# A change to a kernel

A Trainium2 kernel in Tile. Each change is traced through the code before it is run; then its result is given, and at the end why.

## The inputs

The reference program's inputs, by name, type and shape:

~~~text
L0_attn_x: float32 [8, 512, 128]
L0_attn_Wq: float32 [128, 128]
L0_attn_Wk: float32 [128, 128]
L0_attn_Wv: float32 [128, 1024]
L0_attn_Wo: float32 [1024, 128]
L0_ffn_w_gate: float32 [128, 8]
L0_ffn_c_fc: float32 [8, 128, 384]
L0_ffn_c_proj: float32 [8, 192, 128]
L1_attn_Wq: float32 [128, 128]
L1_attn_Wk: float32 [128, 128]
L1_attn_Wv: float32 [128, 128]
L1_attn_Wb: float32 [4, 128]
L1_attn_Wdec: float32 [4, 128]
L1_attn_Wmix: float32 [4, 128]
L1_attn_mix_bias: float32 [4]
L1_attn_wq_conv: float32 [128, 4]
L1_attn_wk_conv: float32 [128, 4]
L1_attn_wv_conv: float32 [128, 4]
L1_attn_onorm_w: float32 [32]
L1_attn_Wo: float32 [128, 128]
L1_ffn_wqkv: float32 [2, 128, 1536]
L1_ffn_q_scale: float32 [2, 64]
L1_ffn_k_scale: float32 [2, 64]
L1_ffn_wo: float32 [2, 512, 128]
L1_ffn_ln_g: float32 [2, 128]
L1_ffn_ln_b: float32 [2, 128]
L1_ffn_w1: float32 [2, 128, 682]
L1_ffn_b1: float32 [2, 682]
L1_ffn_w2: float32 [2, 341, 128]
L1_ffn_b2: float32 [2, 128]
~~~

## The kernel

This version passes the check below. Parts that the changes do not touch are left out, as marked.

~~~python
from contextlib import ExitStack
import numpy as np
import concourse.bass as bass
import concourse.tile as tile
# ... lines 5 to 10 stand in the diff
AX = mybir.AxisListType
PSUM = bass.MemoryType.PSUM
DRAM = bass.MemoryType.DRAM
P = 128
B, T, D = 8, 512, 128
N = B * T
NT = N // P
TPB = T // P
NEG = -1.0e30
def bc(ap, axis, n):
    u = ap.unsqueeze(axis)
    shape = list(u.shape)
    shape[axis] = n
    return u.to_broadcast(shape)
def strided(ap, dims):
    return bass.AP(tensor=ap.tensor, offset=ap.offset, ap=[list(ap.ap[0])] + [list(d) for d in dims])
class Consts:
    def __init__(self, nc, pool):
        self.ident = pool.tile([P, P], F32, name="ident")
        make_identity(nc, self.ident)
        self.ones = pool.tile([P, P], F32, name="ones")
        nc.vector.memset(self.ones, 1.0)
def rsqrt(nc, pool, v, tag):
    r = pool.tile(list(v.shape), F32, name=f"rsq_{tag}", tag=f"rsq{len(v.shape)}")
    h = pool.tile(list(v.shape), F32, name=f"rsh_{tag}", tag=f"rsh{len(v.shape)}")
    nc.scalar.activation(r, v, AF.Sqrt)
    nc.vector.reciprocal(r, r)
    nc.vector.tensor_tensor(h, r, r, ALU.mult)
    nc.vector.tensor_tensor(h, h, v, ALU.mult)
    nc.vector.tensor_scalar(h, h, -0.5, 1.5, ALU.mult, ALU.add)
    nc.vector.tensor_tensor(v, r, h, ALU.mult)
def layernorm_tokens(nc, pool, src, dst, tiles, tag):
    n = len(tiles)
    t0 = tiles[0]
    st = pool.tile([P, n, nc.vector.BN_STATS_DIM], F32, name=f"lnst_{tag}", tag="lnst")
    mv = pool.tile([P, n, 2], F32, name=f"lnmv_{tag}", tag="lnmv")
    for k, t in enumerate(tiles):
        nc.vector.bn_stats(st[:, k, :], src[:, t, :])
        nc.vector.bn_aggr(mv[:, k, :], st[:, k, :])
    rs = pool.tile([P, n], F32, name=f"lnrs_{tag}", tag="lnrs")
    nc.vector.tensor_scalar(rs, mv[:, :, 1], 1e-5, None, ALU.add)
    rsqrt(nc, pool, rs, tag)
    for k, t in enumerate(tiles):
        nc.vector.tensor_scalar(dst[:, t, :], src[:, t, :], mv[:, k, 0:1], rs[:, k : k + 1], ALU.subtract, ALU.mult)
def moe_route(nc, pool, psum, cst, xn, xnT, w_gate, tab):
# ... lines 56 to 63 left out
    mx = pool.tile([P, NT], F32, name="r_mx")
# ... lines 65 to 68 left out
    sm = pool.tile([P, NT], F32, name="r_sm")
# ... lines 70 to 92 left out
    before = pool.tile([P, P], F32, name="before")
# ... lines 94 to 102 left out
    cnt = pool.tile([P, NT, E], F32, name="r_cnt")
    nc.vector.tensor_copy(cnt, cnt_ps)
    inc = pool.tile([P, NT, E], F32, name="r_inc")
    for e in range(E):
        nc.vector.tensor_tensor_scan(inc[:, :, e], cst.ones[:, 0:NT], cnt[:, :, e], 0.0, ALU.mult, ALU.add)
    pos = pool.tile([P, NT, E], F32, name="r_pos")
    nc.vector.tensor_tensor(pos, inc, cnt, ALU.subtract)
    nc.vector.tensor_tensor(pos, pos, pre_ps, ALU.add)
    valid = pool.tile([P, NT, E], F32, name="r_valid")
    nc.vector.tensor_scalar(valid, pos, float(CAP), None, ALU.is_lt)
# ... lines 113 to 117 left out
    nc.vector.tensor_tensor(pos, pos, bc(base, 1, NT), ALU.add)
    wts, gidx = [], []
    for k in range(2):
        nc.vector.tensor_scalar(msk, rank, float(k), None, ALU.is_equal)
        wk = pool.tile([P, NT], F32, name=f"r_w{k}")
        sl = pool.tile([P, NT], F32, name=f"r_slot{k}")
        vl = pool.tile([P, NT], F32, name=f"r_vl{k}")
        for src, dst in ((p, wk), (pos, sl), (valid, vl)):
            nc.vector.tensor_tensor(tmp, msk, src, ALU.mult)
            nc.vector.tensor_reduce(dst, tmp, AX.X, ALU.add)
        off = pool.tile([P, NT], F32, name=f"r_off{k}")
        nc.vector.tensor_scalar(off, vl, -65536.0, 65536.0, ALU.mult, ALU.add)
        nc.vector.tensor_tensor(off, off, sl, ALU.add)
        si = pool.tile([P, NT], I32, name=f"r_si{k}")
        nc.vector.tensor_copy(si, off)
        nc.vector.tensor_tensor(sl, sl, vl, ALU.mult)
        gi = pool.tile([P, NT], I32, name=f"r_gi{k}")
        nc.vector.tensor_copy(gi, sl)
        wts.append(wk)
        gidx.append(gi)
        for t in range(NT):
            nc.gpsimd.indirect_dma_start(
                out=tab[:],
                out_offset=bass.IndirectOffsetOnAxis(ap=si[:, t : t + 1], axis=0),
                in_=xn[:, t, :],
                in_offset=None,
                bounds_check=E * CAP - 1,
# ... lines 145 to 152 stand in the diff
        tp = psum.tile([P, 4, P], F32, name=f"xe_ps{e}", tag="w")
        for t in range(4):
            nc.tensor.transpose(tp[:, t, :], xe[:, t, :], cst.ident)
        xeT = pool.tile([P, 512], F32, name=f"xeT{e}", tag="xeT")
        nc.scalar.copy(xeT, tp.rearrange("p t d -> p (t d)"))
# ... lines 158 to 176 stand in the diff
def moe_combine(nc, pool, tab2, wts, gidx, gate, groups):
    for q in groups:
        for t in range(4 * q, 4 * q + 4):
            gs = []
            for k in range(2):
                g = pool.tile([P, P], F32, name=f"g{k}_{t}", tag=f"g{k}")
                nc.gpsimd.indirect_dma_start(
                    out=g,
                    out_offset=None,
                    in_=tab2[:],
                    in_offset=bass.IndirectOffsetOnAxis(ap=gidx[k][:, t : t + 1], axis=0),
                )
                gs.append(g)
            nc.vector.tensor_scalar(gate[:, t, :], gs[0], wts[0][:, t : t + 1], None, ALU.mult)
            nc.vector.scalar_tensor_tensor(
                gate[:, t, :], gs[1], wts[1][:, t : t + 1], gate[:, t, :], ALU.mult, ALU.add
            )
# ... lines 194 to 218 stand in the diff
            out=self.mask[:, 384:512],
            in_=self.mask[:, 384:512],
            compare_op=ALU.is_ge,
            fill=NEG,
            base=0,
# ... lines 224 to 301 stand in the diff
                    self.mask[:, 512 - w : 512],
                    1.0,
# ... lines 304 to 347 stand in the diff
            cT = self.cx.tile([P, 8, P], F32, name=f"cT{b}_{t}", tag="cT", bufs=2)
            for hf in range(2):
                ps = psum.tile([P, 4, P], F32, name=f"cT_ps{b}_{t}_{hf}", tag="w")
                for c4 in range(4):
                    cc = 4 * hf + c4
                    nc.tensor.transpose(ps[:, c4, :], ctx[:, t, cc * P : (cc + 1) * P], cst.ident)
                nc.scalar.copy(cT[:, 4 * hf : 4 * hf + 4, :], ps)
            for cc in range(8):
# ... lines 356 to 385 stand in the diff
        wp = ctx.enter_context(tc.tile_pool(name="l0w", bufs=1))
# ... lines 387 to 396 stand in the diff
        tab2 = dram.tile([4096, D], F32, name="tab2")
        for k in range(8):
# ... lines 399 to 431 stand in the diff
        self.w = wp.tile([P, 4, 392], F32, name="d_w")
        small = wp.tile([8, P], F32, name="d_small")
        nc.sync.dma_start(out=small[0:4, :], in_=a["L1_attn_Wb"])
        nc.sync.dma_start(out=small[4:8, :], in_=a["L1_attn_Wmix"])
        ps = psum.tile([P, 4, P], F32, name="dw_ps", tag="w")
        nc.tensor.transpose(ps[:, 0, 0:8], small, cst.ident[0:8, 0:8])
        nc.vector.tensor_copy(self.w[:, 3, 384:392], ps[:, 0, 0:8])
        wdec = wp.tile([4, P], F32, name="d_wdec")
        nc.sync.dma_start(out=wdec, in_=a["L1_attn_Wdec"])
        ps = psum.tile([P, 4, P], F32, name="dd_ps", tag="w")
        nc.tensor.transpose(ps[:, 0, 0:4], wdec, cst.ident[0:4, 0:4])
        self.wdec = wp.tile([P, 4, 32], F32, name="d_wdecT")
        nc.vector.tensor_copy(self.wdec, bc(ps[:, 0, 0:4], 2, 32))
        self.mixb = wp.tile([1, 4], F32, name="d_mixb")
        nc.sync.dma_start(out=self.mixb, in_=a["L1_attn_mix_bias"])
        for k, nm in enumerate("qkv"):
            nat = wp.tile([P, P], F32, name=f"d_nat{nm}", tag="d_nat", bufs=2)
            nc.sync.dma_start(out=nat, in_=a[f"L1_attn_W{nm}"])
            cw = wp.tile([P, 4], F32, name=f"d_cw{nm}", tag="d_cw", bufs=2)
            nc.sync.dma_start(out=cw, in_=a[f"L1_attn_w{nm}_conv"])
            ps = psum.tile([P, 4, P], F32, name=f"dw_ps{nm}", tag="w")
            for j in range(4):
                sc = wp.tile([P, P], F32, name=f"d_sc{nm}{j}", tag="d_sc", bufs=2)
                nc.vector.tensor_scalar(sc, nat, cw[:, j : j + 1], None, ALU.mult)
                nc.tensor.transpose(ps[:, j, :], sc, cst.ident)
            nc.vector.tensor_copy(self.w[:, :, k * P : (k + 1) * P], ps)
        nat = wp.tile([P, P], F32, name="d_nato", tag="d_nat", bufs=2)
        nc.sync.dma_start(out=nat, in_=a["L1_attn_Wo"])
        on = wp.tile([P, 1], F32, name="d_on")
        for h in range(4):
            nc.sync.dma_start(out=on[32 * h : 32 * h + 32, :], in_=a["L1_attn_onorm_w"])
        ps = psum.tile([P, 4, P], F32, name="dwo_ps", tag="w")
        nc.tensor.transpose(ps[:, 0, :], nat, cst.ident)
        self.wo = wp.tile([P, P], F32, name="d_wo")
        nc.vector.tensor_scalar(self.wo, ps[:, 0, :], on, None, ALU.mult)
        self.strict = wp.tile([P, 32], F32, name="d_strict")
        self.incl = wp.tile([P, 32], F32, name="d_incl")
        self.block = wp.tile([P, P], F32, name="d_block")
        nc.gpsimd.memset(self.strict, -1.0)
        nc.gpsimd.memset(self.incl, 1.0)
        nc.gpsimd.memset(self.block, 0.0)
        for c in range(4):
            q = slice(32 * c, 32 * c + 32)
# ... lines 475 to 485 left out
    def group(self, tc, xp, g, s1T):
        nc, cst = self.nc, self.cst
        with ExitStack() as ctx:
            gp = ctx.enter_context(tc.tile_pool(name=f"dg{g}", bufs=1))
# ... lines 490 to 494 left out
    def _prepare(self, tc, ctx, xp, g):
        nc, cst, gp = self.nc, self.cst, self.gp
        sp = ctx.enter_context(tc.tile_pool(name=f"ds{g}", bufs=2))
        psum = ctx.enter_context(tc.tile_pool(name=f"dp{g}", bufs=3, space=PSUM))
# ... lines 499 to 502 left out
        vb = gp.tile([P, 4, 4, P], F32, name=f"d_vb{g}")
# ... lines 504 to 508 left out
        for bl in range(4):
# ... lines 510 to 533 left out
            gps = psum.tile([P, T], F32, name=f"d_gps{b}", tag="w")
            nc.tensor.matmul(
                gps, lhsT=self.wdec.rearrange("p h r -> p (h r)"), rhs=xp[:, b, 3 : 3 + T], start=True, stop=True
# ... lines 537 to 558 left out
        for bl in range(4):
            b = 4 * g + bl
            four = slice(4 * bl, 4 * bl + 4)
            qk = qkv[:, four, 0:256].rearrange("p t (h d) -> p t h d", d=32)
# ... lines 563 to 576 left out
        for dst, lt, rt, mask in ((A, kbT, kT, self.strict), (A2T, kT, qT, self.incl)):
            banks = [psa.tile([P, 16, 32], F32, name=f"d_aps{g}_{h}", tag="a") for h in range(4)]
            for bl in range(4):
                for t in range(4):
                    for c in range(4):
                        cols = slice(t * P + 32 * c, t * P + 32 * c + 32)
                        for h in range(4):
                            rows = slice(32 * h, 32 * h + 32)
# ... lines 585 to 608 left out
        TT = gp.tile([P, 64, 32], F32, name=f"d_TT{g}", tag="TT")
# ... lines 610 to 613 left out
    def _scan(self, tc, ctx, g, s1T):
        nc, cst, gp = self.nc, self.cst, self.gp
        qkv, bm, ema, vb, qT, kbT, TT, A2T = self.t
# ... lines 617 to 620 left out
        sp = ctx.enter_context(tc.tile_pool(name=f"dz{g}", bufs=2))
# ... lines 622 to 635 left out
        ms = sp.tile([P, 4, 16], F32, name=f"d_ms{g}", bufs=1)
        for t in range(4):
            O = ps2.tile([P, 4, P], F32, name=f"d_O{g}_{t}", tag="O")
            for c in range(4):
                r = slice(32 * c, 32 * c + 32)
                cols = slice(t * P + 32 * c, t * P + 32 * c + 32)
# ... lines 642 to 654 left out
                nc.scalar.copy(U[r], U_ps[r])
# ... lines 656 to 664 left out
                for b in range(4):
                    nc.tensor.matmul(O[r, b, :], lhsT=qT[:, b, cols], rhs=S[:, b, :], start=True, stop=False)
                    for h in range(4):
                        hd = slice(32 * h, 32 * h + 32)
# ... lines 669 to 672 left out
                nc.vector.tensor_tensor(S, S_ps, bc(self.block, 1, 4), ALU.mult)
            dl = sp.tile([P, 4, P], F32, name=f"d_dl{g}_{t}", tag="dl")
            nc.vector.tensor_tensor(dl, ema[:, :, t, :], O, ALU.subtract)
            d4 = dl.rearrange("p b (h d) -> p b h d", d=32)
            nc.vector.tensor_tensor(d4, d4, bc(mix[:, :, t, 4:8], 3, 32), ALU.mult)
            nc.vector.tensor_tensor(o_all[:, t], O, dl, ALU.add)
            sq = sp.tile([P, 4, P], F32, name=f"d_osq{g}_{t}", tag="osq")
            nc.scalar.activation(sq, o_all[:, t], AF.Square)
            nc.vector.tensor_reduce(
                ms[:, t, :], sq.rearrange("p b (h d) -> p (b h) d", d=32), AX.X, ALU.add
            )
        nc.vector.tensor_scalar(ms, ms, 1.0 / 32, 1e-5, ALU.mult, ALU.add)
        rsqrt(nc, sp, ms, f"dm{g}")
        o4 = o_all.rearrange("p t b (h d) -> p t (b h) d", d=32)
        nc.vector.tensor_tensor(o4, o4, bc(ms, 3, 32), ALU.mult)
        for b in range(4):
            ps = ps2.tile([P, T], F32, name=f"d_oT{g}_{b}", tag="R")
            for t in range(4):
                nc.tensor.transpose(ps[:, t * P : (t + 1) * P], o_all[:, t, b, :], cst.ident)
            oT = sp.tile([P, T], F32, name=f"d_oTs{g}_{b}", tag="oT")
            nc.scalar.copy(oT, ps)
# ... lines 694 to 712 stand in the diff
        with tc.tile_pool(name="dwps", bufs=4, space=PSUM) as psum:
            dl = Delta(nc, wp, psum, cst, a)
        for g in range(2):
            dl.group(tc, xp, g, s1T)
HID = 341
HCH = ((0, P), (P, P), (2 * P, HID - 2 * P))
def rotary_tables():
    half = np.arange(0, 64, 2, dtype=np.float32)
# ... lines 721 to 724 left out
    scale = ((half.astype(np.float64) + 25.6) / 89.6)[None, :] ** ((t - T // 2) / 32.0)[:, None].astype(np.float64)
    scale = np.concatenate([scale, scale], axis=-1)
# ... lines 727 to 729 left out
    return np.stack([cos * scale, sin * scale, cos / scale, sin / scale]).astype(np.float32)
class Ffn:
    def __init__(self, nc, ctx, tc, cst, a):
        self.nc, self.cst, self.a = nc, cst, a
        self.cp = ctx.enter_context(tc.tile_pool(name="fc", bufs=1))
        self.wp = ctx.enter_context(tc.tile_pool(name="fw", bufs=1))
        self.bp = ctx.enter_context(tc.tile_pool(name="fb", bufs=2))
        self.sp = ctx.enter_context(tc.tile_pool(name="fs", bufs=2))
        self.tp = ctx.enter_context(tc.tile_pool(name="ft", bufs=4))
        self.psum = ctx.enter_context(tc.tile_pool(name="fps", bufs=2, space=PSUM))
        self.pss = ctx.enter_context(tc.tile_pool(name="fpss", bufs=3, space=PSUM))
        self.psp = ctx.enter_context(tc.tile_pool(name="fpsp", bufs=2, space=PSUM))
        self.pso = ctx.enter_context(tc.tile_pool(name="fpso", bufs=1, space=PSUM))
        self.rot = self.cp.tile([P, 4, 4, 64], F32, name="f_rot")
        nc.sync.dma_start(out=self.rot, in_=a["rotary"].rearrange("k (t p) d -> p k t d", p=P))
        self.band = self.cp.tile([P, 192], F32, name="f_band")
        nc.gpsimd.memset(self.band, 0.0)
        nc.gpsimd.affine_select(
            out=self.band, in_=self.band, compare_op=ALU.is_ge, fill=NEG, base=0, pattern=[[1, 192]],
            channel_multiplier=-1,
        )
        nc.gpsimd.affine_select(
            out=self.band, in_=self.band, compare_op=ALU.is_ge, fill=NEG, base=64, pattern=[[-1, 192]],
            channel_multiplier=1,
        )
        self.mean = self.cp.tile([P, P], F32, name="f_mean")
        nc.vector.memset(self.mean, 1.0 / D)
    def weights(self, l):
        nc, a, wp, cst = self.nc, self.a, self.wp, self.cst
# ... lines 759 to 766 left out
        for k, (c0, n) in enumerate(HCH):
# ... lines 768 to 773 left out
        cols = wp.tile([P, 3], F32, name=f"f_cols{l}", tag="cols")
        for k, nm in enumerate(("ln_g", "ln_b", "b2")):
            nc.scalar.dma_start(out=cols[:, k : k + 1], in_=a[f"L1_ffn_{nm}"][l])
        self.lg, lb, self.b2 = cols[:, 0:1], cols[:, 1:2], cols[:, 2:3]
        for hf in range(2):
# ... lines 779 to 784 left out
        qk = wp.tile([1, P], F32, name=f"f_qk{l}", tag="qk")
        nc.sync.dma_start(out=qk[:, 0:64], in_=a["L1_ffn_q_scale"][l])
        nc.sync.dma_start(out=qk[:, 64:128], in_=a["L1_ffn_k_scale"][l])
        ps = self.psum.tile([P, P], F32, name=f"f_qkps{l}", tag="w")
        nc.tensor.matmul(ps, lhsT=cst.ones[0:1, :], rhs=qk, start=True, stop=True)
        self.tab = wp.tile([P, 4, 4, 64], F32, name=f"f_tab{l}", tag="tab")
# ... lines 791 to 801 left out
    def add_residual(self, y, b, ps, bias=None):
        nc = self.nc
        for rows, c in ((slice(0, 64), 0), (slice(64, 128), 1)):
# ... lines 805 to 809 left out
    def attention(self, y, l):
        self.proj = {}
        self._project(y, l, 0)
        steps = [(b, t) for b in range(B) for t in range(4)]
        pend = self._scores(l, *steps[0])
        for k, (b, t) in enumerate(steps):
            if t == 1 and b + 1 < B:
                self._project(y, l, b + 1)
            cur = pend
# ... lines 819 to 821 left out
    def _project(self, y, l, b):
        nc, cst = self.nc, self.cst
# ... lines 824 to 828 left out
        for t in range(4):
            h = y[:, b, t * P : (t + 1) * P]
            for m, dst in enumerate((q, k)):
# ... lines 832 to 837 left out
                rc = self.sp.tile([P, 8, 64], F32, name=f"f_rc{u}_{t}_{m}", tag="rc")
# ... lines 839 to 867 left out
    def _scores(self, l, b, t):
        nc = self.nc
        u = f"{l}_{b}"
        _, rq, qT, kT = self.proj[b]
        c0 = 64 if t == 0 else 0
        keys = slice(t * P - 64 + c0, (t + 1) * P)
        mx = self.tp.tile([P, 8], F32, name=f"f_mx{u}_{t}", tag="mx")
        sm = self.tp.tile([P, 8], F32, name=f"f_sm{u}_{t}", tag="sm")
        pr = self.sp.tile([P, 8, 192], F32, name=f"f_pr{u}_{t}", tag="pr")
        for pp in range(2):
            for s in range(2):
                sps = self.pss.tile([P, 2, 192], F32, name=f"f_s{u}_{t}_{pp}_{s}", tag="s")
                rows = slice(64 * s, 64 * s + 64)
# ... lines 881 to 889 left out
                for k2 in range(2):
                    hd = 2 * (2 * pp + k2) + s
                    nc.vector.tensor_tensor_reduce(
# ... lines 893 to 899 left out
                        accum_out=mx[:, hd : hd + 1],
# ... lines 901 to 903 left out
        for hd in range(8):
            nc.scalar.activation(
# ... lines 906 to 908 left out
                scale=rq[:, t, hd : hd + 1],
                bias=nb[:, hd : hd + 1],
                accum_out=sm[:, hd : hd + 1],
            )
        return pr, sm
    def _values(self, y, l, b, t, scored):
        nc, cst = self.nc, self.cst
        u = f"{l}_{b}"
        v = self.proj[b][0]
        pr, sm = scored
# ... lines 919 to 922 left out
        ops = self.pso.tile([P, 8, 64], F32, name=f"f_o{u}_{t}", tag="o")
        for hf in range(2):
# ... lines 925 to 927 left out
            pt = self.sp.tile([P, 4, P], F32, name=f"f_pt{u}_{t}_{hf}", tag="pt")
# ... lines 929 to 935 left out
            for i in range(4):
                hd = 4 * hf + i
                cols = slice(64 * hd, 64 * hd + 64)
# ... lines 939 to 945 left out
        ps = self.psum.tile([P, 4, P], F32, name=f"f_otp{u}_{t}", tag="w")
        of = o.rearrange("p h d -> p (h d)")
# ... lines 948 to 955 left out
    def feed_forward(self, y, l):
        nc, cst = self.nc, self.cst
# ... lines 958 to 960 left out
        for b in range(B):
            h = y[:, b, 0:T]
            mps = self.psum.tile([P, T], F32, name=f"f_mps{l}_{b}", tag="w")
# ... lines 964 to 973 left out
        nc.vector.tensor_scalar(rs, vps, 1e-5, None, ALU.add)
        rsqrt(nc, self.tp, rs, f"fv{l}")
        for b in range(B):
            rps = self.psum.tile([P, T], F32, name=f"f_rps{l}_{b}", tag="w")
            for t in range(4):
                k = 4 * b + t
                nc.tensor.matmul(
                    rps[:, t * P : (t + 1) * P],
                    lhsT=rs[:, k : k + 1].to_broadcast([P, P]),
                    rhs=cst.ident,
# ... lines 984 to 988 left out
            ms = []
            for k, (c0, n) in enumerate(HCH):
                gps = self.pss.tile([P, T], F32, name=f"f_g{l}_{b}_{k}", tag="s")
                nc.tensor.matmul(gps[0:n], lhsT=self.w1[:, HID + c0 : HID + c0 + n], rhs=hn, start=True, stop=True)
                gl = self.sp.tile([P, T], F32, name=f"f_gl{l}_{b}_{k}", tag="pp")
                nc.scalar.activation(gl[0:n], gps[0:n], AF.Gelu, bias=self.b1[0:n, 3 + k : 4 + k])
                aps = self.psp.tile([P, T], F32, name=f"f_a{l}_{b}_{k}", tag="p")
                nc.tensor.matmul(aps[0:n], lhsT=self.w1[:, c0 : c0 + n], rhs=hn, start=True, stop=True)
                m = self.sp.tile([P, T], F32, name=f"f_m{l}_{b}_{k}", tag=("rc", "rs", "pt")[k])
                nc.vector.scalar_tensor_tensor(
                    m[0:n], aps[0:n], self.b1[0:n, k : k + 1], gl[0:n], ALU.add, ALU.mult
                )
                ms.append(m)
            ps = self.psum.tile([P, T], F32, name=f"f_w2ps{l}_{b}", tag="w")
            for k, (c0, n) in enumerate(HCH):
                nc.tensor.matmul(ps, lhsT=self.w2[0:n, k, :], rhs=ms[k][0:n], start=(k == 0), stop=(k == 2))
            self.add_residual(y, b, ps, self.b2)
def skew(nc, xp, y):
    nc.gpsimd.memset(y[64:128, :, 0:1], 0.0)
    nc.gpsimd.memset(y[0:64, :, T : T + 1], 0.0)
    for b in range(B):
        nc.vector.tensor_copy(y[0:64, b, 0:T], xp[0:64, b, 3 : 3 + T])
        nc.scalar.copy(y[64:128, b, 1 : T + 1], xp[64:128, b, 3 : 3 + T])
def layer1_ffn(nc, tc, cst, a, y):
    with ExitStack() as ctx:
        f = Ffn(nc, ctx, tc, cst, a)
        for l in range(2):
# ... lines 1016 to 1022 stand in the diff
        for b in range(B):
            g = pool.tile([P, T + 1], F32, name=f"fin_g{b}", tag="g")
            nc.scalar.activation(g, y[:, b, :], AF.Silu)
            for rows, c in ((slice(0, 64), 0), (slice(64, 128), 1)):
                nc.vector.tensor_tensor(s1T[rows, b, :], s1T[rows, b, :], g[rows, c : c + T], ALU.mult)
            ps = psum.tile([P, 4, P], F32, name=f"fin_ps{b}", tag="w")
# ... lines 1029 to 1060 stand in the diff
    "L0_attn_Wk",
    "L0_attn_Wv",
    "L0_attn_Wo",
    "L0_ffn_w_gate",
    "L0_ffn_c_fc",
    "L0_ffn_c_proj",
    "L1_attn_Wq",
    "L1_attn_Wk",
    "L1_attn_Wv",
# ... lines 1070 to 1089 left out
_COLUMNS = {
# ... lines 1091 to 1094 left out
    "L1_ffn_ln_g": (2, D, 1),
    "L1_ffn_ln_b": (2, D, 1),
    "L1_ffn_b1": (2, 2 * HID, 1),
    "L1_ffn_b2": (2, D, 1),
}
def kernel(**inputs):
# ... lines 1101 to 1108 left out
    arrays, aps = {}, {}
    for name, v in data.items():
        arrays[f"in_{name}_dram"] = v
        aps[name] = nc.dram_tensor(f"in_{name}_dram", v.shape, mybir.dt.from_np(v.dtype), kind="ExternalInput").ap()
# ... lines 1113 to 1117 left out
~~~

## The check

Each version is built for the chip and then run in the instruction-level simulator with its race detector on. The run must end, and the outputs must be finite and agree with the reference within bounds. A version can fail by a data race, a semaphore race, a deadlock, NaN or inf, wrong values, a read of memory that it has not written, or a refusal by the build. The simulator fills memory that was never written with NaN and refuses most reads of bytes that still belong to an earlier tile. Tile gives a tile its slot at its first write; tiles of one tag take their slots in the order in which the code first writes them, while other ready work may be reordered; a deadlock over slots is found when the kernel is built.

## Change 1, to the kernel above

~~~diff
--- before.py
+++ after.py
@@ -5,6 +5,8 @@
 from concourse import mybir
 from concourse.masks import make_identity
 F32 = mybir.dt.float32
+F32R = mybir.dt.float32r
+BF16 = mybir.dt.bfloat16
 I32 = mybir.dt.int32
 AF = mybir.ActivationFunctionType
 ALU = mybir.AluOpType
@@ -145,8 +147,14 @@
                 oob_is_err=False,
             )
     return wts, gidx
-def moe_experts(nc, pool, psum, cst, tab, tab2, cfc, cp0, cp1, experts):
+def moe_experts(nc, pool, psum, cst, tab, tab2, c_fc, c_proj, experts):
     for e in experts:
+        cfc = pool.tile([P, 384], F32, name=f"cfc{e}", tag="cfc", bufs=2)
+        nc.sync.dma_start(out=cfc, in_=c_fc[e])
+        cp0 = pool.tile([P, P], F32, name=f"cp0_{e}", tag="cp0", bufs=2)
+        nc.sync.dma_start(out=cp0, in_=c_proj[e, 0:P, :])
+        cp1 = pool.tile([64, P], F32, name=f"cp1_{e}", tag="cp1", bufs=2)
+        nc.sync.dma_start(out=cp1, in_=c_proj[e, P:192, :])
         rows = slice(e * 512, (e + 1) * 512)
         xe = pool.tile([P, 4, P], F32, name=f"xe{e}", tag="xe")
         nc.sync.dma_start(out=xe, in_=tab[rows, :].rearrange("(t p) d -> p t d", p=P))
@@ -158,19 +166,19 @@
         ms = []
         for c0, n in ((0, P), (P, 64)):
             aps = psum.tile([P, 512], F32, name=f"ea{e}_{c0}", tag="w")
-            nc.tensor.matmul(aps[:n], lhsT=cfc[:, e, c0 : c0 + n], rhs=xeT, start=True, stop=True)
+            nc.tensor.matmul(aps[:n], lhsT=cfc[:, c0 : c0 + n], rhs=xeT, start=True, stop=True)
             sa = pool.tile([P, 512], F32, name=f"esa{e}_{c0}", tag="esa")
             nc.scalar.activation(sa[:n], aps[:n], AF.Silu)
             gps = psum.tile([P, 512], F32, name=f"eg{e}_{c0}", tag="w")
-            nc.tensor.matmul(gps[:n], lhsT=cfc[:, e, 192 + c0 : 192 + c0 + n], rhs=xeT, start=True, stop=True)
+            nc.tensor.matmul(gps[:n], lhsT=cfc[:, 192 + c0 : 192 + c0 + n], rhs=xeT, start=True, stop=True)
             m = pool.tile([P, 512], F32, name=f"em{e}_{c0}", tag=f"em{c0}")
             nc.vector.tensor_tensor(m[:n], gps[:n], sa[:n], ALU.mult)
             ms.append(m)
         ops = psum.tile([P, 4, P], F32, name=f"eo{e}", tag="w")
         for t in range(4):
             cols = slice(t * P, (t + 1) * P)
-            nc.tensor.matmul(ops[:, t, :], lhsT=ms[0][:, cols], rhs=cp0[:, e, :], start=True, stop=False)
-            nc.tensor.matmul(ops[:, t, :], lhsT=ms[1][:64, cols], rhs=cp1[:, e, :], start=False, stop=True)
+            nc.tensor.matmul(ops[:, t, :], lhsT=ms[0][:, cols], rhs=cp0, start=True, stop=False)
+            nc.tensor.matmul(ops[:, t, :], lhsT=ms[1][:64, cols], rhs=cp1, start=False, stop=True)
         oe = pool.tile([P, 4, P], F32, name=f"oe{e}", tag="oe")
         nc.vector.tensor_copy(oe, ops)
         nc.scalar.dma_start(out=tab2[rows, :].rearrange("(t p) d -> p t d", p=P), in_=oe)
@@ -194,25 +202,15 @@
         g4 = gate[:, 4 * q : 4 * q + 4, :]
         nc.scalar.activation(g4, g4, AF.Silu)
 class Attn0:
-    def __init__(self, nc, ctx, tc, cst, wpool, Wq, Wk, Wv, Wo):
+    def __init__(self, nc, ctx, tc, cst, wpool, dram, Wq, Wk, Wv, Wo):
         self.nc, self.cst = nc, cst
-        self.wq = wpool.tile([P, 4, 4, 32], F32, name="wq0")
-        self.wk = wpool.tile([P, 4, 4, 32], F32, name="wk0")
+        self.wqk = wpool.tile([P, 2, P], F32, name="wqk0")
+        nc.sync.dma_start(out=self.wqk[:, 0, :], in_=Wq)
+        nc.sync.dma_start(out=self.wqk[:, 1, :], in_=Wk)
         self.wv = wpool.tile([P, 1024], F32, name="wv0")
         self.wo = wpool.tile([P, 8, P], F32, name="wo0")
-        for w, src, nm in ((self.wq, Wq, "q"), (self.wk, Wk, "k")):
-            raw = wpool.tile([P, P], F32, name=f"wraw_{nm}", tag="wraw")
-            nc.sync.dma_start(out=raw, in_=src)
-            nc.vector.memset(w, 0.0)
-            nc.vector.tensor_copy(
-                w.rearrange("p g i k -> p (g i) k")[:, :, 0:8], raw.rearrange("p (h k) -> p h k", k=8)
-            )
         nc.scalar.dma_start(out=self.wv, in_=Wv)
         nc.scalar.dma_start(out=self.wo, in_=Wo.rearrange("(c p) d -> p c d", p=P))
-        krow = wpool.tile([P, 4, 32], F32, name="krowT")
-        nc.vector.memset(krow, 0.0)
-        nc.vector.memset(krow[:, :, 8:9], 1.0)
-        self.krowT = krow
         self.mask = wpool.tile([P, 512], F32, name="mask0")
         nc.gpsimd.memset(self.mask, 0.0)
         nc.gpsimd.affine_select(
@@ -224,78 +222,79 @@
             pattern=[[-1, P]],
             channel_multiplier=1,
         )
-        self.maskT = wpool.tile([P, P], F32, name="maskT0")
-        nc.gpsimd.memset(self.maskT, 0.0)
+        maskT = wpool.tile([P, P], F32, name="maskT0")
+        nc.gpsimd.memset(maskT, 0.0)
         nc.gpsimd.affine_select(
-            out=self.maskT,
-            in_=self.maskT,
+            out=maskT,
+            in_=maskT,
             compare_op=ALU.is_ge,
             fill=NEG,
             base=0,
             pattern=[[1, P]],
             channel_multiplier=-1,
         )
-        self.maxes = []
-        for k in range(2):
-            m = wpool.tile([P, 4, P], F32, name=f"maxes{k}")
-            nc.gpsimd.memset(m, 0.0)
-            self.maxes.append(m)
-        self.vp = ctx.enter_context(tc.tile_pool(name="a0v", bufs=1))
-        self.qk = ctx.enter_context(tc.tile_pool(name="a0qk", bufs=2))
+        self.maskT = wpool.tile([P, P], BF16, name="maskT0b")
+        nc.vector.tensor_copy(self.maskT, maskT)
+        self.identb = wpool.tile([P, P], BF16, name="ident0b")
+        nc.vector.tensor_copy(self.identb, cst.ident)
+        self.QS, self.KS, self.qk_d, self.m_d = [], [], [], []
+        for n in range(2):
+            self.QS.append(wpool.tile([P, 4, T], F32R, name=f"QS{n}"))
+            self.KS.append(wpool.tile([P, 4, T], F32R, name=f"KS{n}"))
+            nc.gpsimd.memset(self.KS[n].bitcast(F32), 1.0)
+            self.qk_d.append(dram.tile([4, P, T], F32, name=f"qk_d{n}"))
+            self.m_d.append(dram.tile([2, 16, T], F32, name=f"m_d{n}"))
+        self.vp = ctx.enter_context(tc.tile_pool(name="a0v", bufs=2))
+        self.qk = ctx.enter_context(tc.tile_pool(name="a0qk", bufs=1))
         self.pt = ctx.enter_context(tc.tile_pool(name="a0pt", bufs=2))
         self.cx = ctx.enter_context(tc.tile_pool(name="a0cx", bufs=1))
         self.sm = ctx.enter_context(tc.tile_pool(name="a0sm", bufs=4))
-        self.pss = ctx.enter_context(tc.tile_pool(name="a0pss", bufs=4, space=PSUM))
-        self.psc = ctx.enter_context(tc.tile_pool(name="a0psc", bufs=2, space=PSUM))
-    def start(self, psum):
+        self.pss = ctx.enter_context(tc.tile_pool(name="a0pss", bufs=5, space=PSUM))
+        self.psc = ctx.enter_context(tc.tile_pool(name="a0psc", bufs=1, space=PSUM))
+    def values(self, psum, xnT, b, hf):
         nc = self.nc
-        kps = psum.tile([P, P], F32, name="krow_ps", tag="w")
-        nc.tensor.transpose(kps, self.krowT.rearrange("p i k -> p (i k)"), self.cst.ident)
-        self.krow = self.sm.tile([P, 1], F32, name="krow", bufs=1)
-        nc.vector.tensor_copy(self.krow, kps[:, 0:1])
-    def values(self, psum, xnT, b):
-        nc = self.nc
-        vb = self.vp.tile([P, 4, 16, 65], F32, name=f"vb{b}", tag="vb")
+        vb = self.vp.tile([P, 4, 8, 65], F32, name=f"vb{b}_{hf}", tag="vb")
         nc.gpsimd.memset(vb[:, :, :, 64:65], 1.0)
         for t in range(4):
-            for hf in range(2):
-                ps = psum.tile([P, 512], F32, name=f"v_ps{b}_{t}_{hf}", tag="w")
-                nc.tensor.matmul(
-                    ps,
-                    lhsT=xnT[:, b * T + t * P : b * T + (t + 1) * P],
-                    rhs=self.wv[:, hf * 512 : (hf + 1) * 512],
-                    start=True,
-                    stop=True,
-                )
-                nc.scalar.copy(
-                    vb[:, t, 8 * hf : 8 * hf + 8, 0:64], ps.rearrange("p (h d) -> p h d", d=64)
-                )
+            ps = psum.tile([P, 512], F32, name=f"v_ps{b}_{t}_{hf}", tag="w")
+            nc.tensor.matmul(
+                ps,
+                lhsT=xnT[:, b * T + t * P : b * T + (t + 1) * P],
+                rhs=self.wv[:, hf * 512 : (hf + 1) * 512],
+                start=True,
+                stop=True,
+            )
+            nc.scalar.copy(vb[:, t, :, 0:64], ps.rearrange("p (h d) -> p h d", d=64))
         return vb
-    def queries(self, psum, xnT, b, g):
-        nc, cst = self.nc, self.cst
-        tok = slice(b * T, (b + 1) * T)
-        qps = psum.tile([P, 512], F32, name=f"q_ps{b}_{g}", tag="w")
-        nc.tensor.matmul(
-            qps, lhsT=self.wq[:, g].rearrange("p i k -> p (i k)"), rhs=xnT[:, tok], start=True, stop=True
-        )
-        q1 = self.qk.tile([P, 512], F32, name=f"q1_{b}_{g}", tag="q1")
-        nc.scalar.copy(q1, qps)
-        kps = psum.tile([P, 512], F32, name=f"k_ps{b}_{g}", tag="w")
-        nc.tensor.matmul(
-            kps, lhsT=self.wk[:, g].rearrange("p i k -> p (i k)"), rhs=xnT[:, tok], start=True, stop=True
-        )
-        k1 = self.qk.tile([P, 512], F32, name=f"k1_{b}_{g}", tag="k1")
-        nc.scalar.activation(k1, kps, AF.Identity, bias=self.krow)
-        mxs = self.maxes[g % 2]
+    def stack(self, psum, xnT, b):
+        nc = self.nc
+        n = b % 2
+        hl = self.qk.tile([P, 4, T], F32R, name=f"hl{b}", tag="hl")
+        for m in range(2):
+            ps = psum.tile([P, T], F32, name=f"qk_ps{b}_{m}", tag="w")
+            nc.tensor.matmul(ps, lhsT=self.wqk[:, m, :], rhs=xnT[:, b * T : (b + 1) * T], start=True, stop=True)
+            nc.scalar.copy(hl[:, 2 * m, :], ps)
+            nc.vector.tensor_tensor(hl[:, 2 * m + 1, :], ps, hl[:, 2 * m, :], ALU.subtract)
+        nc.sync.dma_start(out=self.qk_d[n].rearrange("s p t -> p s t"), in_=hl.bitcast(F32))
+        for dst, parts in ((self.QS[n], (0, 0, 1)), (self.KS[n], (2, 3, 2))):
+            for r, s in enumerate(parts):
+                src = self.qk_d[n][s].rearrange("(g i d) t -> i d g t", i=4, d=8)
+                for i in range(4):
+                    r0 = 32 * i + 8 * r
+                    nc.sync.dma_start(out=dst[r0 : r0 + 8].bitcast(F32), in_=src[i])
+    def maxima(self, b, g, mxs):
+        nc = self.nc
+        q, k = self.QS[b % 2], self.KS[b % 2]
         for qb in range(4):
             w = (qb + 1) * P
             for i in range(4):
-                rows = slice(32 * i, 32 * i + 32)
+                rows = slice(32 * i, 32 * i + 24)
                 s = self.pss.tile([P, 512], F32, name=f"s{b}_{g}_{qb}_{i}", tag="s")
                 nc.tensor.matmul(
-                    s[:, 0:w], lhsT=q1[rows, qb * P : (qb + 1) * P], rhs=k1[rows, 0:w], start=True, stop=True
+                    s[:, 0:w], lhsT=q[rows, g, qb * P : (qb + 1) * P], rhs=k[rows, g, 0:w], start=True, stop=True
                 )
                 jk = self.sm.tile([P, 512], F32, name=f"jk{b}_{g}_{qb}_{i}", tag="jk", bufs=2)
+                h = 4 * g + i
                 nc.vector.tensor_tensor_reduce(
                     jk[:, 0:w],
                     s[:, 0:w],
@@ -304,44 +303,71 @@
                     -3.0e38,
                     ALU.add,
                     ALU.max,
-                    accum_out=mxs[:, qb, 32 * i + 8 : 32 * i + 9],
+                    accum_out=mxs[:, qb, h : h + 1],
                 )
-        mps = psum.tile([P, 512], F32, name=f"m_ps{b}_{g}", tag="w")
+    def place_maxima(self, psum, b, mxs):
+        nc, cst = self.nc, self.cst
+        n = b % 2
+        ps = psum.tile([16, T], F32, name=f"m_ps{b}", tag="w")
         for qb in range(4):
-            nc.tensor.transpose(mps[:, qb * P : (qb + 1) * P], mxs[:, qb, :], cst.ident)
-        q2 = self.qk.tile([P, 512], F32, name=f"q2_{b}_{g}", tag="q2")
-        nc.vector.tensor_tensor(q2, q1, mps, ALU.subtract)
-        return k1, q2
-    def probs(self, b, h, k1, q2):
+            nc.tensor.transpose(ps[:, qb * P : (qb + 1) * P], mxs[:, qb, :], cst.ident)
+        mh = self.qk.tile([16, 2, T], F32R, name=f"mh{b}", tag="mh")
+        nc.scalar.activation(mh[:, 0, :], ps, AF.Copy, scale=-1.0)
+        nc.vector.scalar_tensor_tensor(mh[:, 1, :], ps, -1.0, mh[:, 0, :], ALU.mult, ALU.subtract)
+        nc.sync.dma_start(out=self.m_d[n].rearrange("s h t -> h s t"), in_=mh.bitcast(F32))
+        src = self.m_d[n].rearrange("s (g i) t -> i s g t", i=4)
+        for i in range(4):
+            r0 = 32 * i + 24
+            nc.sync.dma_start(out=self.QS[n][r0 : r0 + 2].bitcast(F32), in_=src[i])
+    PTC = (0, 512, 1024, 896)
+    @staticmethod
+    def head(hp, e):
+        return 8 * (hp // 4) + hp % 4 + 4 * e
+    def probs(self, b, hp):
         nc = self.nc
-        i = h % 4
-        rows = slice(32 * i, 32 * i + 32)
-        pt = self.pt.tile([P, 4, 512], F32, name=f"pt{b}_{h}", tag="pt")
-        for j in range(4):
+        q, k = self.QS[b % 2], self.KS[b % 2]
+        pt = self.pt.tile([P, 2, 1280], F32, name=f"pt{b}_{hp}", tag="pt")
+        sc = float(8.0**-0.5)
+        def block(s, c0, e, j):
+            h = self.head(hp, e)
+            g, i = h // 4, h % 4
+            rows = slice(32 * i, 32 * i + 26)
             w = 512 - j * P
-            s = self.pss.tile([P, 512], F32, name=f"st{b}_{h}_{j}", tag="s")
             nc.tensor.matmul(
-                s[:, 0:w], lhsT=k1[rows, j * P : (j + 1) * P], rhs=q2[rows, j * P : 512], start=True, stop=True
-            )
-            nc.vector.tensor_tensor(s[:, 0:P], s[:, 0:P], self.maskT, ALU.add)
-            nc.scalar.activation(pt[:, j, j * P : 512], s[:, 0:w], AF.Exp, scale=float(8.0**-0.5))
+                s[:, c0 : c0 + w], lhsT=k[rows, g, j * P : (j + 1) * P], rhs=q[rows, g, j * P : T],
+                start=True, stop=False,
+            )
+            nc.tensor.matmul(s[:, c0 : c0 + P], lhsT=self.identb, rhs=self.maskT, start=False, stop=True)
+        for e in range(2):
+            for n, js in enumerate(((0,), (1, 3))):
+                s = self.pss.tile([P, 512], F32, name=f"st{b}_{hp}_{e}_{n}", tag="s")
+                for j in js:
+                    block(s, self.PTC[j] - 512 * n, e, j)
+                nc.scalar.activation(pt[:, e, 512 * n : 512 * n + 512], s, AF.Exp, scale=sc)
+        s = self.pss.tile([P, 2, 256], F32, name=f"st{b}_{hp}_2", tag="s")
+        for e in range(2):
+            block(s.rearrange("p e q -> p (e q)"), 256 * e, e, 2)
+        nc.scalar.activation(pt[:, :, 1024:1280], s, AF.Exp, scale=sc)
         return pt
-    def weigh(self, b, h, pt, vb, ctx):
+    def weigh(self, b, hp, pt, vb, ctx):
         nc = self.nc
-        c = self.psc.tile([P, 4, 65], F32, name=f"c{b}_{h}", tag="c")
-        for qb in range(4):
-            for j in range(qb + 1):
-                nc.tensor.matmul(
-                    c[:, qb, :],
-                    lhsT=pt[:, j, qb * P : (qb + 1) * P],
-                    rhs=vb[:, j, h, :],
-                    start=(j == 0),
-                    stop=(j == qb),
-                )
-        rc = self.sm.tile([P, 4], F32, name=f"rc{b}_{h}", tag="rc")
-        nc.vector.reciprocal(rc, c[:, :, 64])
-        nc.vector.tensor_tensor(ctx[:, :, h * 64 : (h + 1) * 64], c[:, :, 0:64], bc(rc, 2, 64), ALU.mult)
-    def project(self, psum, b, ctx, s_all):
+        for e in range(2):
+            h = self.head(hp, e)
+            c = self.psc.tile([P, 4, 65], F32, name=f"c{b}_{h}", tag="c")
+            for qb in range(4):
+                for j in range(qb + 1):
+                    c0 = self.PTC[j] + (qb - j) * P
+                    nc.tensor.matmul(
+                        c[:, qb, :],
+                        lhsT=pt[:, e, c0 : c0 + P],
+                        rhs=vb[:, j, h % 8, :],
+                        start=(j == 0),
+                        stop=(j == qb),
+                    )
+            rc = self.sm.tile([P, 4], F32, name=f"rc{b}_{h}", tag="rc")
+            nc.vector.reciprocal(rc, c[:, :, 64])
+            nc.vector.tensor_tensor(ctx[:, :, h * 64 : (h + 1) * 64], c[:, :, 0:64], bc(rc, 2, 64), ALU.mult)
+    def project(self, psum, b, ctx):
         nc, cst = self.nc, self.cst
         sps = self.psc.tile([P, 4, P], F32, name=f"so_ps{b}", tag="c")
         for t in range(4):
@@ -356,30 +382,44 @@
                 nc.tensor.matmul(
                     sps[:, t, :], lhsT=cT[:, cc, :], rhs=self.wo[:, cc, :], start=(cc == 0), stop=(cc == 7)
                 )
-        nc.vector.tensor_copy(s_all[:, 4 * b : 4 * b + 4, :], sps)
-    def run(self, psum, xnT, s_all, between):
-        groups = [(b, g) for b in range(B) for g in range(4)]
-        kq = self.queries(psum, xnT, 0, 0)
-        pt = self.probs(0, 0, *kq)
-        for n, (b, g) in enumerate(groups):
-            if g == 0:
-                vb = self.values(psum, xnT, b)
+        s = self.cx.tile([P, 4, P], F32, name=f"s0_{b}", tag="s0", bufs=3)
+        nc.vector.tensor_copy(s, sps)
+        return s
+    def run(self, psum, xnT, after):
+        def mx(b):
+            return self.sm.tile([P, 4, 16], F32, name=f"mxs{b}", tag="mxs", bufs=2)
+        self.stack(psum, xnT, 0)
+        mxs = mx(0)
+        for g in range(4):
+            self.maxima(0, g, mxs)
+        self.place_maxima(psum, 0, mxs)
+        vb = [self.values(psum, xnT, 0, 0), None]
+        steps = [(b, hp) for b in range(B) for hp in range(8)]
+        pt = self.probs(0, 0)
+        for n, (b, hp) in enumerate(steps):
+            if hp == 0:
                 ctx = self.cx.tile([P, 4, 1024], F32, name=f"ctx{b}", tag="ctx")
-            nxt = groups[n + 1] if n + 1 < len(groups) else None
-            for i in range(4):
-                cur = pt
-                if i == 1 and nxt:
-                    kq2 = self.queries(psum, xnT, *nxt)
-                if i < 3:
-                    pt = self.probs(b, 4 * g + i + 1, *kq)
-                elif nxt:
-                    kq = kq2
-                    pt = self.probs(nxt[0], 4 * nxt[1], *kq)
-                self.weigh(b, 4 * g + i, cur, vb, ctx)
-            if g == 3:
-                self.project(psum, b, ctx, s_all)
-                between(b)
-def layer0(nc, tc, cst, a, x, dram):
+                if b + 1 < B:
+                    self.stack(psum, xnT, b + 1)
+                    mxs = mx(b + 1)
+            cur = pt
+            if n + 1 < len(steps):
+                pt = self.probs(*steps[n + 1])
+            if b + 1 < B:
+                if hp in (1, 2, 4, 5):
+                    self.maxima(b + 1, (1, 2, 4, 5).index(hp), mxs)
+                if hp == 6:
+                    self.place_maxima(psum, b + 1, mxs)
+            if hp == 2:
+                vb[1] = self.values(psum, xnT, b, 1)
+            if hp == 6 and b + 1 < B:
+                nxt = self.values(psum, xnT, b + 1, 0)
+            self.weigh(b, hp, cur, vb[hp // 4], ctx)
+            if hp == 7:
+                s = self.project(psum, b, ctx)
+                vb = [nxt, None]
+                after(b, s)
+def layer0(nc, tc, cst, a, xin, x1, dram):
     with ExitStack() as ctx:
         big = ctx.enter_context(tc.tile_pool(name="l0big", bufs=1))
         psum = ctx.enter_context(tc.tile_pool(name="l0ps", bufs=2, space=PSUM))
@@ -387,10 +427,9 @@
         rp = ctx.enter_context(tc.tile_pool(name="l0r", bufs=1))
         lp = ctx.enter_context(tc.tile_pool(name="l0ln", bufs=2))
         ep = ctx.enter_context(tc.tile_pool(name="l0e", bufs=1))
-        gp = ctx.enter_context(tc.tile_pool(name="l0g", bufs=4))
+        gp = ctx.enter_context(tc.tile_pool(name="l0g", bufs=2))
         xn = big.tile([P, NT, D], F32, name="xn0")
         xnT = big.tile([P, N], F32, name="xnT0")
-        s_all = big.tile([P, NT, D], F32, name="s0")
         zero = wp.tile([P, 512], F32, name="zero")
         nc.gpsimd.memset(zero, 0.0)
         tab = dram.tile([4096, D], F32, name="tab")
@@ -399,33 +438,36 @@
             nc.gpsimd.dma_start(
                 out=tab[k * 512 : (k + 1) * 512, :].rearrange("(p t) d -> p (t d)", p=P), in_=zero
             )
-        at = Attn0(nc, ctx, tc, cst, wp, a["L0_attn_Wq"], a["L0_attn_Wk"], a["L0_attn_Wv"], a["L0_attn_Wo"])
-        cfc = wp.tile([P, 8, 384], F32, name="cfc")
-        nc.scalar.dma_start(out=cfc, in_=a["L0_ffn_c_fc"].rearrange("e d f -> d e f"))
-        cp0 = wp.tile([P, 8, P], F32, name="cp0")
-        nc.scalar.dma_start(out=cp0, in_=a["L0_ffn_c_proj"][:, 0:P, :].rearrange("e f d -> f e d"))
-        cp1 = wp.tile([64, 8, P], F32, name="cp1")
-        nc.scalar.dma_start(out=cp1, in_=a["L0_ffn_c_proj"][:, P:192, :].rearrange("e f d -> f e d"))
-        at.start(psum)
-        for q in range(4):
-            layernorm_tokens(nc, lp, x, xn, list(range(8 * q, 8 * q + 8)), f"a{q}")
         for q in range(8):
+            xt = lp.tile([P, 4, D], F32, name=f"x0_{q}", tag="x0")
+            nc.sync.dma_start(out=xt, in_=xin[q * T : (q + 1) * T, :].rearrange("(t p) d -> p t d", p=P))
+            layernorm_tokens(nc, lp, xt, xn[:, 4 * q : 4 * q + 4, :], list(range(4)), f"a{q}")
             ps = psum.tile([P, 4, P], F32, name=f"xnT_ps{q}", tag="w")
             for k in range(4):
                 nc.tensor.transpose(ps[:, k, :], xn[:, 4 * q + k, :], cst.ident)
             nc.scalar.copy(xnT[:, q * 512 : (q + 1) * 512], ps.rearrange("p k d -> p (k d)"))
+        at = Attn0(
+            nc, ctx, tc, cst, wp, dram, a["L0_attn_Wq"], a["L0_attn_Wk"], a["L0_attn_Wv"], a["L0_attn_Wo"]
+        )
         wts, gidx = moe_route(nc, rp, psum, cst, xn, xnT, a["L0_ffn_w_gate"], tab)
         gate = xn
-        def between(b):
-            if b == 3:
-                moe_experts(nc, ep, psum, cst, tab, tab2, cfc, cp0, cp1, range(8))
-            if b == 5:
+        held = []
+        def after(b, s):
+            held.append((b, s))
+            if b == 0:
+                moe_experts(nc, ep, psum, cst, tab, tab2, a["L0_ffn_c_fc"], a["L0_ffn_c_proj"], range(8))
+                return
+            if b == 1:
                 moe_combine(nc, gp, tab2, wts, gidx, gate, range(8))
-        at.run(psum, xnT, s_all, between)
-        for b in range(B):
-            ts = slice(4 * b, 4 * b + 4)
-            nc.vector.tensor_tensor(s_all[:, ts, :], s_all[:, ts, :], gate[:, ts, :], ALU.mult)
-            nc.vector.tensor_tensor(x[:, ts, :], x[:, ts, :], s_all[:, ts, :], ALU.add)
+            for b, s in held:
+                xr = gp.tile([P, 4, D], F32, name=f"xr{b}", tag="xr")
+                rows = slice(b * T, (b + 1) * T)
+                nc.sync.dma_start(out=xr, in_=xin[rows, :].rearrange("(t p) d -> p t d", p=P))
+                nc.gpsimd.tensor_tensor(s, s, gate[:, 4 * b : 4 * b + 4, :], ALU.mult)
+                nc.gpsimd.tensor_tensor(xr, xr, s, ALU.add)
+                nc.sync.dma_start(out=x1[rows, :].rearrange("(t p) d -> p t d", p=P), in_=xr)
+            held.clear()
+        at.run(psum, xnT, after)
 class Delta:
     def __init__(self, nc, wp, psum, cst, a):
         self.nc, self.cst = nc, cst
@@ -694,19 +736,20 @@
             wps = ps2.tile([P, T], F32, name=f"d_wo{g}_{b}", tag="O")
             nc.tensor.matmul(wps, lhsT=self.wo, rhs=oT, start=True, stop=True)
             nc.vector.tensor_copy(s1T[:, 4 * g + b, :], wps)
-def transpose_normalized(nc, tc, cst, x, xp):
+def transpose_normalized(nc, tc, cst, x1, xp):
     with ExitStack() as ctx:
         lp = ctx.enter_context(tc.tile_pool(name="t1", bufs=2))
         psum = ctx.enter_context(tc.tile_pool(name="t1ps", bufs=4, space=PSUM))
         nc.gpsimd.memset(xp[:, :, 0:3], 0.0)
-        for q in range(4):
-            xn = lp.tile([P, 8, D], F32, name=f"xn1_{q}", tag="xn")
-            layernorm_tokens(nc, lp, x[:, 8 * q : 8 * q + 8, :], xn, list(range(8)), f"b{q}")
-            for k in range(2):
-                ps = psum.tile([P, 4, P], F32, name=f"xp_ps{q}_{k}", tag="w")
-                for t in range(4):
-                    nc.tensor.transpose(ps[:, t, :], xn[:, 4 * k + t, :], cst.ident)
-                nc.scalar.copy(xp[:, 2 * q + k, 3 : 3 + T], ps.rearrange("p t d -> p (t d)"))
+        for b in range(B):
+            x = lp.tile([P, 4, D], F32, name=f"x1_{b}", tag="x1")
+            nc.sync.dma_start(out=x, in_=x1[b * T : (b + 1) * T, :].rearrange("(t p) d -> p t d", p=P))
+            xn = lp.tile([P, 4, D], F32, name=f"xn1_{b}", tag="xn")
+            layernorm_tokens(nc, lp, x, xn, list(range(4)), f"b{b}")
+            ps = psum.tile([P, 4, P], F32, name=f"xp_ps{b}", tag="w")
+            for t in range(4):
+                nc.tensor.transpose(ps[:, t, :], xn[:, t, :], cst.ident)
+            nc.scalar.copy(xp[:, b, 3 : 3 + T], ps.rearrange("p t d -> p (t d)"))
 def layer1_attention(nc, tc, cst, a, xp, s1T):
     with ExitStack() as ctx:
         wp = ctx.enter_context(tc.tile_pool(name="dw", bufs=1))
@@ -1016,7 +1059,7 @@
             f.weights(l)
             f.attention(y, l)
             f.feed_forward(y, l)
-def finish(nc, tc, cst, x, y, s1T, out):
+def finish(nc, tc, cst, x1, y, s1T, out):
     with ExitStack() as ctx:
         pool = ctx.enter_context(tc.tile_pool(name="fin", bufs=3))
         psum = ctx.enter_context(tc.tile_pool(name="finps", bufs=4, space=PSUM))
@@ -1029,32 +1072,28 @@
             for t in range(4):
                 nc.tensor.transpose(ps[:, t, :], s1T[:, b, t * P : (t + 1) * P], cst.ident)
             o = pool.tile([P, 4, P], F32, name=f"fin_o{b}", tag="o")
-            nc.vector.tensor_tensor(o, x[:, 4 * b : 4 * b + 4, :], ps, ALU.add)
+            nc.sync.dma_start(out=o, in_=x1[b * T : (b + 1) * T, :].rearrange("(t p) d -> p t d", p=P))
+            nc.vector.tensor_tensor(o, o, ps, ALU.add)
             nc.sync.dma_start(out=out[b * T : (b + 1) * T, :].rearrange("(t p) d -> p t d", p=P), in_=o)
 def network(tc, out, a):
     nc = tc.nc
     with ExitStack() as ctx:
         cp = ctx.enter_context(tc.tile_pool(name="const", bufs=1))
         dram = ctx.enter_context(tc.tile_pool(name="dram", bufs=1, space=DRAM))
-        x = cp.tile([P, NT, D], F32, name="x")
         xin = a["L0_attn_x"].rearrange("b t d -> (b t) d")
-        for q in range(4):
-            rows = slice(q * 8 * P, (q + 1) * 8 * P)
-            nc.sync.dma_start(
-                out=x[:, 8 * q : 8 * q + 8, :], in_=xin[rows, :].rearrange("(t p) d -> p t d", p=P)
-            )
+        x1 = dram.tile([N, D], F32, name="x1")
         cst = Consts(nc, cp)
-        layer0(nc, tc, cst, a, x, dram)
+        layer0(nc, tc, cst, a, xin, x1, dram)
         yp = ctx.enter_context(tc.tile_pool(name="resid", bufs=1))
         y = yp.tile([P, B, T + 1], F32, name="y")
         s1T = yp.tile([P, B, T], F32, name="s1T")
         with tc.tile_pool(name="xp", bufs=1) as xpp:
             xp = xpp.tile([P, B, T + 3], F32, name="xp")
-            transpose_normalized(nc, tc, cst, x, xp)
+            transpose_normalized(nc, tc, cst, x1, xp)
             skew(nc, xp, y)
             layer1_attention(nc, tc, cst, a, xp, s1T)
         layer1_ffn(nc, tc, cst, a, y)
-        finish(nc, tc, cst, x, y, s1T, out.rearrange("b t d -> (b t) d"))
+        finish(nc, tc, cst, x1, y, s1T, out.rearrange("b t d -> (b t) d"))
 _INS = [
     "L0_attn_x",
     "L0_attn_Wq",
~~~

### Trace

**1. The diff, hunk by hunk.**
- Header: names `F32R` and `BF16`.
- `moe_experts`: weights are loaded per expert under tags cfc, cp0, cp1 (bufs=2), and the `e` index goes away.
- `Attn0.__init__`: packed `wqk`, bf16 `maskT` and `identb`, `QS`/`KS` [P,4,512] F32R twice, DRAM `qk_d`/`m_d`; PSUM pss 4→5, psc 2→1; a0v holds half the heads.
- `values`, `stack`, `maxima`, `place_maxima` replace `values` and `queries`.
- `probs`/`weigh`: two heads at a time, packed pt [P,2,1280], mask added by matmul.
- `project`/`run`: s0 tile with bufs=3, new schedule.
- `layer0`: x0 loads, `after`/`held`, residual to DRAM `x1`.
- `transpose_normalized`, `finish`, `network`: read `x1` instead of the SBUF `x`.

**2. Experts.** `cfc[:, c0:c0+n]` covers 0:192 and `cfc[:, 192+c0:...]` covers 192:384 of a [128,384] tile. `cp1` is [64,128] against `ms[1][:64]`. Each tile is loaded for expert e before its matmuls. With bufs=2, expert 2 takes expert 0's slot after expert 0's matmuls, which come earlier in the code. No later expert is needed to free a slot, so this closes.

**3. PSUM count.** l0ps has 2 banks for tag w, a0pss 5, a0psc 1: 8 in all, and the chip has 8. Before it was 2+4+2. [P,2,256] F32 is 2048 bytes, [P,4,65] is 1040, and [16,512] is 2048 per partition: one bank each. With one psc buffer, `c` for e=0 is evacuated by `reciprocal` and `tensor_tensor` before e=1 writes it. `sps` waits only for the last of these, while `project` takes its transposes from l0ps. No cycle.

**4. SBUF total, bytes per partition, moe_route's pool R apart.**
- Before: const 1024+16384; big 49152; l0w 42496; a0v 16640; a0qk 12288; a0pt 16384; a0cx 24576; a0sm about 4256; l0ln about 704; l0e 12288; l0g 4096. Sum about 200288+R.
- After: const 1024; big 32768; l0w 47104 (QS and KS are 32768 of it); a0v 2×8320=16640; a0qk 8192+4096=12288; a0pt 20480; a0cx 16384+8192+6144=30720; a0sm about 4736; l0ln about 4544; l0e 17408; l0g 6144. Sum about 193856+R.

The passing version fitted with the same R, and the new sum is about 6400 smaller. Later phases also lose `x`. Space closes.

**5. Stacked rows.** The projection puts head h, dim d on partition 8h+d, with h=4g+i. The DRAM view `"(g i d) t -> i d g t"` gives `src[i]` shape [8,4,512], which matches `dst[r0:r0+8]`. For i=3, r=2, r0=112 and rows 112:120 are written. hl slots are 0 qhi, 1 qlo, 2 khi, 3 klo. QS takes (0,0,1) and KS (2,3,2), so the products are qhi·khi + qhi·klo + qlo·khi. Only the small qlo·klo is missing. Rows 32i..32i+23 are therefore complete before `maxima` reads `32*i : 32*i + 24`.

**6. Are rows 24 and 25 written before `probs` reads 26 rows?** KS is filled with 1.0 by `memset`, and the later DMAs touch only offsets 0..23, so rows 24 and 25 stay 1.0. For QS, `place_maxima` writes `r0 = 32*i + 24`, two rows from `m_d`, with `src[i]` shape [2,4,512]. It holds −m high and −m low for head 4g+i. QS offsets 26..31 are never written and never read, since the slice ends at 26. The order of calls also fits: the prologue calls `place_maxima(0)` before `probs(0,0)`, and for b+1 it comes at hp=6 while `probs(b+1,0)` comes at hp=7. Closed.

**7. Maxima coverage.** hp 1, 2, 4, 5 give g 0, 1, 2, 3, and each writes `mxs[:, qb, 4g+i]` for four i and four qb. All 64 columns are written before the transposes. Each transpose maps [128,16] to [16,128] with the 128×128 identity. An error in m is the same for all keys of a query and cancels in the normalisation.

**8. Reuse of QS/KS.** At (b,0), `stack(b+1)` writes parity (b+1)%2. Its last readers are those of `probs(b-1,7)`, issued at (b-1,6). For b=3 this is QS[0], last read by batch 2. Batch 3 reads QS[1]. The DRAM round trip needs the completion semaphore, because the Trainium skill's DMA page says two DMAs on one engine are not ordered. `qk_d` and `m_d` are tiles of a pool, so write and read are tracked dependencies and get waits. Closed.

**9. DMA dtype.** F32R destinations would cast, which the DMA page allows only from GpSimd. Both sides are F32 here: `hl.bitcast(F32)`, `dst[...].bitcast(F32)`, `mh.bitcast(F32)`. No cast goes out on sync. The matmul operands `k` and `q` are both F32R, and the mask pair both BF16. The Trainium skill does not say whether a builder demands rounded producers. The high and low parts are written to F32R by compute, and 1.0 needs no rounding.

**10. PSUM groups in `probs`.** For n=1, j=1 writes columns 0:384 with start=True, then the mask adds to 0:128, whose bits are set. Then j=3 writes 384:512 with start=True, which clears the bank's bits but not data, and its mask adds to 384:512. Block 1 gets no further add. j=2 is the same at 0 and 256 for two heads. Could those two heads use different row tiles into one bank? `head(hp,e)` differs by 4, so i=h%4 is equal: for hp=5, heads 9 and 13 both have i=1. The maxima for different i use separate banks. The mask matmul spans all rows and follows on the same PE. The matmul with the stop flag covers only 128 columns, and on trn2 last_mm has no effect. Nothing fails here.

**11. Packing.** Widths: j=0 0:512, j=1 512:896, j=3 896:1024, j=2 1024:1280. All 1280 columns of both e are written. `weigh` for qb=3, j=2 reads 1024+128=1152:1280; for qb=3, j=3 it reads 896:1024. Right. `maskT` keeps query ≥ key, and identb.T@maskT returns it. −1e30 scaled gives exp 0, not NaN, and the key that attains the maximum m keeps the sum positive.

**12. Values.** hp 0..3 cover heads 0..7, hp 4..7 cover 8..15, and `h % 8` indexes the half. `values(b,1)` at hp=2 takes the slot of (b-1,1), read last at (b-1,7). `nxt` at hp=6 takes (b,0)'s slot, read last at hp=3. pt has two slots: new and current. For b=7 the stale `nxt` is never used.

**13. Held residuals.** after(0) keeps s0 and runs the experts; after(1) combines and stores batches 0 and 1. At most two are held in three slots. `gate` is all written by `moe_combine(range(8))` before any product; it overwrites `xn`, whose scatter reads were traced earlier. The GpSimd operations touch SBUF only. Every row of `x1` is written for b 0..7 before `transpose_normalized` reads it, and `finish` reads the same rows.

**14. Weighing.** No fault was found. The riskiest access is `q[rows, g, j*P:T]` with 26 rows, closed by the two-row DMA at `r0 = 32 * i + 24` and the KS memset. What remains uncertain is how the builder treats F32R operands filled through F32 views. The forecast is a pass.

Verdict before the run: it passes the check (chance of passing: 80 in 100).

### Result

The version passed the check.

## Why change 1 passed

A near version failed with a data race:

~~~text
PsumBankConflict: PSUM bank conflict (core 0): PE WRITE(st0_0_2_1086) and the earlier PE WRITE(st0_0_2_1086) both use PSUM bank 4, partitions 0-31, and nothing orders them: the earlier instruction is PE instruction #170 and engine PE is only synchronized with PE instructions through #155. PSUM collision: two Tensor Engine matmuls from different row tiles (stationary operands at SBUF partitions 0 and 32, tiling mode 32x128) write the same PSUM bank quadrant (partitions 0-127 and 0-127) without ordering. The PE array runs different row tiles of one tiling mode concurrently; on trn2 this is NRT error 1004 (PSUM_COLLISION) at 4 or more fp32 columns per matmul and silently wrong sums at 1-2 colum [cut]
~~~

From that version to this one:

~~~diff
--- before.py
+++ after.py
@@ -321,4 +321,7 @@
             nc.sync.dma_start(out=self.QS[n][r0 : r0 + 2].bitcast(F32), in_=src[i])
     PTC = (0, 512, 1024, 896)
+    @staticmethod
+    def head(hp, e):
+        return 8 * (hp // 4) + hp % 4 + 4 * e
     def probs(self, b, hp):
         nc = self.nc
@@ -327,5 +330,5 @@
         sc = float(8.0**-0.5)
         def block(s, c0, e, j):
-            h = 2 * hp + e
+            h = self.head(hp, e)
             g, i = h // 4, h % 4
             rows = slice(32 * i, 32 * i + 26)
@@ -350,5 +353,5 @@
         nc = self.nc
         for e in range(2):
-            h = 2 * hp + e
+            h = self.head(hp, e)
             c = self.psc.tile([P, 4, 65], F32, name=f"c{b}_{h}", tag="c")
             for qb in range(4):
~~~

The place most easily broken is the last score tile of `probs`, `s = self.pss.tile([P, 2, 256], ...)`. Two heads write this one PSUM bank: `block(s.rearrange("p e q -> p (e q)"), 256 * e, e, 2)`. The stationary operand is `k[rows, g, ...]` with `rows = slice(32 * i, 32 * i + 26)` and `i = h % 4`, so the head number picks the row tile.

The near version used `h = 2 * hp + e`. For hp=0 that gives heads 0 and 1, at SBUF partitions 0 and 32. Its message names tile `st0_0_2`, bank 4, stationary operands at partitions 0 and 32, and tiling mode 32x128. The pair is likely the two score matmuls. The mask matmul issued between them did not order them for the checker, and disjoint columns did not help.

Here `return 8 * (hp // 4) + hp % 4 + 4 * e` makes the two heads differ by 4. So i is equal, and both use one row tile: heads 0 and 4, or 9 and 13. The other shared tile, `js` of (1, 3), holds a single head and so one i. `weigh` uses the same `self.head`, so probabilities meet the right values.

The rule is in the message and on the PSUM page of the Trainium skill: different row tiles may not write one bank quadrant at the same time.

On a chip. No chip run of this version is shown, and a pass in the simulator leaves that open.

The trace in hindsight. The forecast was right. Step 10 decided it: it asked whether two heads in one bank could use different row tiles and closed this with `head(hp,e)`, i equal, heads 9 and 13 for hp=5.

The recount agrees, among others, with 2+5+1=8 banks, the l0w sum of 47104, the totals of 200288 and 193856, rows 112:120, and the packed reads 1152:1280 and 896:1024.

Step 14 ranked the 26-row read as the riskiest access. The near run points to the shared bank of step 10 instead.

Steps 9 and 14 left open how the builder treats F32R operands filled through F32 views; this build and run accepted them. Step 4 relied on the unprinted R, equal on both sides, and the build found space.

To carry over. When a change packs score blocks of two heads into one PSUM bank, compute the start partition of each matmul's stationary operand for every pair of one tiling mode that writes one bank quadrant: they must share a row tile or be ordered, since disjoint columns or a full-height matmul between them did not satisfy the checker here.
